# Layer norm, causal multi-head attention, parallel quantised feed-forward branch and residual sum

A Trainium2 kernel in raw Bass, and a series of changes to it. Each change is traced through the code, then its result is given.

The kernel takes 16 batches of 512 tokens by 256 channels, and a straight-line prelude is followed by a body that steps through four head groups of twelve slots per batch. The tensor engine forms scores in the three `SB_` banks and transposed scores in the three `STB` banks, and most of its other products (V, maxima, transposes, projection, feed-forward) take turns in the two `MBS` banks as `ORDER` numbers them. The vector engine takes row maxima and low parts, the scalar engine does the exponentials and most copies out of PSUM, and the gpsimd engine masks, quantises and adds. The sync queue, and in places the scalar queue, moves data between on-chip layouts by DMA. Each engine runs its own program, and handovers are semaphore counts, most of which rise with chunk or batch.

## The inputs

The reference program's inputs, by name, type and shape:

~~~text
L0_attn_x: float32 [16, 512, 256]
L0_attn_w_qkv: float32 [768, 256]
L0_attn_b_qkv: float32 [768]
L0_attn_w_proj: float32 [256, 256]
L0_attn_b_proj: float32 [256]
L0_attn_pos_independent: float32 [64, 2]
L0_ffn_kernel: bfloat16 [256, 256]
L0_ffn_input_scale: float32 [1]
L0_ffn_kernel_scale: float32 [1]
L0_ffn_bias: bfloat16 [256]
~~~

## The kernel

This version passes the check below. Parts that the changes do not touch are left out, as marked.

~~~python
import itertools
from contextlib import ExitStack
import numpy as np
import concourse.bass as bass
from concourse import mybir
P = 128
B, T, C = 16, 512, 256
H, HD = 16, 16
TT = T // P
CT = C // P
G = 4
HU = H // G
BASE = 2500
EPS = 1e-5
PAIRS = H // 2
ROWS = 4
SLOTS = 12
CHUNKS = 12
ROW = G * SLOTS
WJ = [T - P * j for j in range(TT)]
LAST_SLOT = [3, 7, 11]
QUERY_TILES = [(3,)] * 4 + [(2,)] * 4 + [(1, 0)] * 4
PV_AT = [(1, 0), (2, 3), (3, 3), (0, 0)]
PV_REST_AT = {0: (1, 3), 3: (0, 3)}
MT_AT, FIRST_MT_AT = [(0, 3), (1, 3), (2, 3), (3, 3)], (0, 2)
QK_AT = [(0, 6), (0, 9), (1, 6), (1, 9)]
V_AT = [(2, 6), (2, 9)]
FF_AT = [(2, 0), (2, 0)]
PJ_AT = [(3, 0), (3, 6)]
T_AT = (3, 9)
OUT_AT = 4
FIRST_MT_OUT_AT = (0, 3)
MAX_AT, FIRST_MAX_AT = 2, (0, 1)
QK_HI_AT, QK_LO_AT = [(0, 6), (0, 9), (1, 6), (1, 9)], [(0, 7), (0, 10), (1, 7), (1, 10)]
V_OUT_AT = [(2, 6), (2, 9)]
AH_AT = [(2, 2), (2, 3)]
FF_OUT_AT = [(2, 0), (2, 1)]
RESULT_AT = [(3, 1), (3, 6)]
NORM_AT = [(3, 1), (3, 3), (3, 4), (3, 6)]
XH_AT = [(3, 9), (3, 10)]
XL_AT = [(3, 9), (0, 2)]
INVERT_AT, LAST_INVERT_AT = (0, 8), (2, 11)
LAST_DENOMINATORS_AT, LAST_INVERSES_AT = (3, 7), (3, 9)
STATS_AT, AGGR_AT = [(1, 3), (1, 3), (1, 6), (1, 6)], (1, 7)
MAGIC_AT, FIRST_MAGIC_AT = [(2, 1), (2, 2), (2, 3)], [(0, 1), (0, 3), (0, 4)]
FIRST_CHUNKS = [0, 1, 4, 5, 8, 9, 2, 3, 6, 7, 10, 11]
KINDS = ("PV", "MT", "QK", "V", "FF", "PJ", "T")
ORDER = [(KINDS[kind], i) for _, kind, i in sorted((at, kind, i) for kind, ats in enumerate(
    (PV_AT, MT_AT, QK_AT, V_AT, FF_AT, PJ_AT, [T_AT, T_AT])) for i, at in enumerate(ats))]
assert len(ORDER) % 2 == 0
MISC_BANK = {job: n % 2 for n, job in enumerate(ORDER)}
MASKED = -1.0e30
LEAST = -3.0e38
Q_HI, K_HI = slice(0, 2), slice(0, 3, 2)
Q_LO, K_LO = 2, 1
# ... lines 56 to 62 left out
ALU = mybir.AluOpType
ACT = mybir.ActivationFunctionType
AX_X = mybir.AxisListType.X
AX_XY = mybir.AxisListType.XY
def due(jobs, g, k, lag=0):
    return [i for i, (jg, jk) in enumerate(jobs) if SLOTS * jg + jk == SLOTS * g + k - lag]
def position_tables():
# ... lines 70 to 76 left out
def build(nc, x, w_qkv, b_qkv, w_proj, b_proj, pos, ffn_w, s_in, s_k, ffn_b, feat_q, feat_k, out):
    with ExitStack() as ctx:
        def sb(name, shape, dt):
            return ctx.enter_context(nc.sbuf_tensor(name, shape, dt))
        def ps(name, shape):
            return ctx.enter_context(nc.psum_tensor(name, shape, F32))
        def sem(name):
            return ctx.enter_context(nc.semaphore(name))
        STK = sb("stacks", [P, PAIRS, 2, T], F32R)
        EXT = sb("low_features", [P, PAIRS // 2, 2, T], F32R)
        PROBS = sb("probs", [P, HU * (T + sum(WJ))], F32)
        X = sb("x_ring", [P, 4, TT, C], F32)
        XN = sb("xn", [P, TT, C], F32)
        XH = sb("xnT_hi", [P, CT, T], F32R)
        XL = sb("xnT_lo", [P, CT, T], F32R)
        QKP = sb("qk_parts", [P, 2, ROWS, 2, T], F32R)
        VA = sb("v_ones", [P, TT, H, HD, 2], F32)
        VS = sb("v_rows", [P, TT, C], F32)
        OT = sb("out_T", [P, T], F32)
        AS = sb("attn", [P, 2, CT, T], F32)
        DEN = sb("denominators", [P, T // 8], F32)
        RT = sb("last_inverses_T", [P, 2, TT * HU], F32)
        RTX = sb("last_inverses_T_wide", [P, 2, TT * HU, HD], F32)
        RDEN = sb("denominators_inv", [P, T // 8], F32)
        AH = sb("attn_hi", [P, CT, T], F32R)
        AL = sb("attn_lo", [P, CT, T], F32R)
        XB = sb("xnT_bf16", [P, CT, T], BF16)
        QZ = sb("quant_work", [P, 2, CT, T], F32)
        QT, QM = QZ[:, 0], QZ[:, 1]
        QE = XN[:, :, :].rearrange("p t c -> p (t c)").rearrange("p (a n) -> p a n", n=T)
        XQ = sb("xq", [P, CT, T], BF16)
        Y1 = XB[:, :, :].rearrange("p a n -> p (a n)").rearrange("p (t c) -> p t c", c=C)
        MX = sb("row_max", [P, 2, 72], F32)
        MTS = sb("neg_max_T", [HU * 2 * TT, 2, P], F32R)
        ST6 = sb("bn_six", [P, TT, 6], F32)
        MV = sb("mean_var", [P, TT, 2], F32)
        VE = sb("var_eps", [P, TT], F32)
        RSTD = sb("rstd", [P, TT], F32)
        NH = sb("neg_half", [P, TT], F32)
        NM = sb("neg_mean", [P, TT], F32)
        NMR = sb("neg_mean_rstd", [P, TT], F32)
        WH = sb("w_qkvT_hi", [P, CT, 3 * C], F32R)
        WL = sb("w_qkvT_lo", [P, CT, 3 * C], F32R)
        PH = sb("w_projT_hi", [P, CT, C], F32R)
        PL = sb("w_projT_lo", [P, CT, C], F32R)
        KQ = sb("ffn_w_q", [P, CT, C], BF16)
        IDF = sb("ident_f32", [P, P], F32)
        NID = sb("neg_ident_f32", [P, P], F32)
        CMQ = sb("causal_mask_q", [P, T], BF16)
        BQ = sb("b_qkv", [P, 6], F32)
        BP = sb("b_proj", [P, C], F32)
        BF = sb("b_ffn", [P, C], BF16)
        SC = sb("ffn_scales", [P, 5], F32)
        POS = sb("pos_col", [P, 1], F32)
        HEAD = sb("same_head", [P, P], F32)
        ROWC = sb("rows_of_head", [P, 4], F32)
        CSUM = sb("const_bias", [P, 2], F32)
        CPART = sb("const_bias_parts", [P, 5, 2], F32)
        CLO = sb("const_bias_hi", [P, 2], F32R)
        RB = QE
# ... lines 137 to 144 left out
        SB_ = [ps(f"score_{i}", [P, 512]) for i in "abc"]
        STB = [ps(f"scoreT_{i}", [P, 512]) for i in "abc"]
        MBS = [ps("misc_a", [P, 512]), ps("misc_b", [P, 512])]
# ... lines 148 to 242 left out
        def by_pairs(a):
            return a.rearrange("p (i j) -> p j i", j=4)
        def pair_rows(u):
            return slice(u % 4, P, 4)
        def head_rows(h):
            return slice(64 * (h % 2) + h // 2, 64 * (h % 2) + 64, 4)
# ... lines 249 to 260 left out
        def max_rows(g, h):
# ... lines 262 to 264 left out
            return STK[o + 11:o + 16:4, u, 0, :].bitcast(F32)
        def send_max(eng, g, heads=range(HU)):
            for h in heads:
                eng.dma_start(max_rows(g, h), MTS[2 * TT * h:2 * TT * h + 2 * TT, g % 2, :].bitcast(F32)) \
                    .then_inc(max_loaded[g], 16)
        def wait_alone(eng, always, *pairs):
            held = [(s, v if isinstance(v, int) else eng.compute_val(v)) for s, v in pairs]
            eng.wait_ge(*always)
            for s, v in held:
                eng.wait_ge(s, v)
        def send_attn(eng, b, g):
            r = 64 * (g % 2)
            eng.dma_start(attn_row(b)[r:r + HU * HD, g // 2, :], OT[0:P:2, :]).then_inc(ot_stored[g % 2], 16)
            eng.dma_start(DEN[32 * g:32 * g + 32, :], OT[1:P:2 * HD, :]).then_inc(den_loaded[g % 2], 16)
        def store_last(eng, t):
# ... lines 280 to 282 left out
        recips = nc.dram_tensor("recips", (H, T), F32, kind="Internal").ap()
# ... lines 284 to 288 left out
        @block.sync
        def _(sp):
            def load_x(b):
                sp.dma_start(x_slot(b), x[bass.ds(b, 1), :, :].rearrange("o (t p) c -> p (o t) c", p=P)) \
                    .then_inc(x_loaded, 16)
            def load_stack(b, g):
                for u in (2 * g, 2 * g + 1):
                    sp.dma_start(STK[:, u, :, :].bitcast(F32), QKP[pair_rows(u), u // 4, :, :, :].bitcast(F32)) \
                        .then_inc(stack_loaded[g], 16)
            def load_max(b, g):
                sp.wait_ge(mts_ready, 4 * b + g + 1)
                send_max(sp, g)
            def regroup(b, g, early):
                if g == 0 and not early:
                    wait_alone(sp, (w_loaded, 16), (al_ready, b), (rc_ready, b), (ot_ready, 4 * b + g + 1))
                else:
                    sp.wait_ge(ot_ready, 4 * b + g + 1)
                send_attn(sp, b, g)
            def store_recips(b):
                wait_alone(sp, (w_loaded, 16), (rc_ready, b + 1), (rb_loaded, 32 * (b + 1)))
                sp.dma_start(recips.rearrange("h (e j) -> (h e) j", e=8), RDEN[:, :]).then_inc(rc_stored, 16)
# ... lines 310 to 318 left out
            def first_heads_recips():
                sp.wait_ge(rc_ready, B)
                sp.wait_ge(rb_loaded, 32 * B)
                sp.dma_start(recips[0:8, :].rearrange("h (e j) -> (h e) j", e=8), RDEN[0:64, :]).then_inc(rc_stored, 16)
                sp.wait_ge(rc_stored, 16 * B)
                sp.wait_ge(div_done, B - 1)
                sp.dma_start(RB[:, 0, :], recips[0:8, :].unsqueeze(1).broadcast_to([8, HD, T])).then_inc(rb_loaded, 16)
# ... lines 326 to 335 left out
            sp.dma_start(SC[:, 1:2], s_k.partition_broadcast(P)).then_inc(small_loaded, 16)
            sp.dma_start(BP[:, :], b_proj.partition_broadcast(P)).then_inc(small_loaded, 16)
            sp.dma_start(BF[:, :], ffn_b.partition_broadcast(P)).then_inc(small_loaded, 16)
            sp.dma_start(wp_raw, w_proj.rearrange("(m p) c -> p m c", p=P)).then_inc(small_loaded, 16)
# ... lines 340 to 358 left out
            load_low_features(1)
            sp.wait_ge(mts_ready, 1)
            send_max(sp, 0, (0, 1))
            load_stack(0, 2)
# ... lines 363 to 366 left out
            def body(b, first, last, load):
                if not first:
                    sp.wait_ge(st_ready, ROW * b)
                load_stack(b, 3)
                if not first:
                    regroup(b - 1, 3, False)
                load_max(b, 1)
                if load:
                    if not first:
                        sp.wait_ge(out_stored, 16 * b)
                    sp.wait_ge(x_loaded, 16 * (b + 2))
                    load_x(b + 2)
                if not first:
                    store_recips(b - 1)
                if not last:
                    wait_alone(sp, (w_loaded, 16), (st_ready, ROW * b + SLOTS),
                               (ql_ready, 4 * (b + 1) + 2))
                    load_stack(b + 1, 0)
                if not first:
                    spread_recips(b - 1, last)
                load_max(b, 2)
                regroup(b, 0, first)
                if not last:
                    wait_alone(sp, (w_loaded, 16), (st_ready, ROW * b + 2 * SLOTS))
                    load_stack(b + 1, 1)
                load_max(b, 3)
                regroup(b, 1, first)
                if last:
                    first_heads_recips()
                if not last:
                    wait_alone(sp, (w_loaded, 16), (st_ready, ROW * b + 3 * SLOTS),
                               (ql_ready, 4 * (b + 1) + 4))
                    load_stack(b + 1, 2)
                if not last:
                    load_max(b + 1, 0)
                regroup(b, 2, first)
                if not first and not last:
                    store_out(b)
# ... lines 405 to 414 left out
        def _(pe):
# ... lines 416 to 433 left out
            def job_T(b, ct):
                if ct == 0:
                    pe.wait_ge(xn_ready, TT * (b + 1))
                bank = misc("T", ct, b - 2)
                for t in range(TT):
                    last = nc.tensor.transpose(bank[:, P * t:P * t + P], XN[:, t, P * ct:P * ct + P], IDF[:, :])
                last.then_inc(t_ready, 1)
# ... lines 441 to 447 left out
            def by_tokens(bank, i, ah, al, bh, bl):
# ... lines 449 to 452 left out
                return last
            def job_V(b, i):
                by_tokens(misc("V", i, b - 1), i, XH, XL, lambda ct: WH[:, ct, 2 * C:3 * C], lambda ct: WL[:, ct, 2 * C:3 * C]) \
                    .then_inc(v_ready, 1)
            def job_PJ(b, i):
                if i == 0:
                    pe.wait_ge(al_ready, b + 2)
                by_tokens(misc("PJ", i, b + 1), i, AH, AL, lambda ct: PH[:, ct, :], lambda ct: PL[:, ct, :]).then_inc(pj_ready, 1)
# ... lines 461 to 470 left out
            def job_MT(b, g):
                pe.wait_ge(mh_done, 4 * b + g + 1)
                bank = misc("MT", (g - 1) % G, b if g else b - 1)
                for part, ident in enumerate((IDF, NID)):
                    last = mm(bank[0:HU * 2 * TT, 0:P], MX[:, g % 2, 32 * part:32 * part + 32], ident[:, :],
                              start=(part == 0), stop=(part == 1))
                last.then_inc(mt_ready, 1)
            def scores(b, g, c, n=None):
                early = n is not None
                n = CHUNKS * g + c if n is None else n
                rows, u = rows_of(HU * g + (c % 4 ^ 1))
                if c == 0 and not early:
                    pe.wait_ge(stack_loaded[g], 32 * (b + 1))
                if n >= 3 or not early:
                    pe.wait_ge(max_done, ROW * b + n - 2)
                o = 0
                for qt in QUERY_TILES[c]:
                    w = P * (qt + 1)
                    last = mm(SB_[n % 3][:, o:o + w], STK[rows, u, 0, P * qt:P * qt + P], STK[rows, u, 1, 0:w],
                              start=True, stop=True)
                    o += w
                    if qt == QUERY_TILES[c][-1]:
                        last.then_inc(s_ready, 1)
                    yield
# ... lines 495 to 516 left out
            def in_turn(*streams):
                streams = list(streams)
                while streams:
                    streams = [x for x in streams if next(x, streams) is not streams]
            def pv(b, g, tiles, then):
                if 0 in tiles:
                    if g == 0:
                        pe.wait_ge(va_ready, b + 1)
                    misc("PV", g, b if g < 3 else b + 1)
                elif then and g < 3:
                    job_MT(*then)
                bank = misc_of("PV", g)
                for j in tiles:
                    pe.wait_ge(mask_done, 12 * b + 3 * g + min(j, 2) + 1)
                    for i in range(HU):
                        last = mm(bank[32 * i:32 * i + 32, P * j:T],
                                  VA[:, j, HU * g + i, :, :].rearrange("p d a -> p (d a)"),
                                  probs(g, j)[:, i, :], start=(j == 0), stop=(j == TT - 1))
                    if j == 0 and then:
                        job_MT(*then)
                if TT - 1 in tiles:
                    last.then_inc(pv_done, 1)
                if 0 not in tiles and then and g == 3:
                    job_MT(*then)
# ... lines 541 to 560 left out
            pe.wait_ge(feat_raw, 48)
            mm(STB[1][:, 0:2], HEAD[:, :], POS[:, 0:1].broadcast_to([P, 2]), start=True, stop=True).then_inc(csum_ready, 1)
            warm(8, STB[2])
            pe.wait_ge(setup_lo, 2)
# ... lines 565 to 578 left out
            def project_bias():
                pe.wait_ge(setup_lo, 4)
                pe.wait_ge(bq_scaled, 1)
                for ct in range(CT):
                    for i, w in enumerate((PH, PL)):
                        last = mm(STB[0][:, 0:C], BQ[:, 4 + ct:5 + ct].broadcast_to([P, P]), w[:, ct, :].bitcast(F32),
                                  start=(ct == 0 and i == 0), stop=(ct == CT - 1 and i == 1))
                last.then_inc(bp_ready, 1)
            def warm_halves(n):
                for _ in range(n):
                    for half, bank in ((slice(0, 64), STB[2]), (slice(64, P), STB[1])):
                        mm(bank[:, :], STK[half, 0, 1, 0:P], STK[half, 0, 0, :], start=True, stop=True)
            pe.wait_ge(first_pair, 16)
            for n, c in enumerate(FIRST_CHUNKS):
                if n == CHUNKS // 2:
                    pe.wait_ge(stack_loaded[0], 32)
                in_turn(scores(0, 0, c, n))
                warm_halves(1)
            for ct in range(CT):
                for m in range(2):
                    last = nc.tensor.transpose(STB[0][:, C * ct + P * m:C * ct + P * m + P], wp_raw[:, m, P * ct:P * ct + P],
                                               IDF[:, :])
            last.then_inc(setup_T, 1)
            warm_halves(2)
            pe.wait_ge(ident_steps, 8)
            job_MT(0, 0)
            for c in range(CHUNKS):
                in_turn(scores(0, 1, c))
                if c in (1, 3):
                    job_V(0, c // 2)
                elif c == 5:
                    for ct in range(CT):
                        job_T(1, ct)
                elif c == 7:
                    project_bias()
                else:
                    warm_halves(1)
            pe.wait_ge(consts_made, 4)
            pe.wait_ge(bp_made, 1)
            def last_denominators(g):
                pe.wait_ge(ot_ready, 4 * (B - 1) + g + 1)
                for t in range(TT):
                    o = HU * (TT * (g - 2) + t)
                    last = mm(SB_[2][:, o:o + HU], OT[:, P * t:P * t + P], IDF[:, 1:P:2 * HD], start=True, stop=True)
                last.then_inc(lt_ready, 1)
            def last_inverses(g):
                r = 64 * (g % 2)
                pe.wait_ge(lw_ready, g - 1)
                for t in range(TT):
                    last = mm(SB_[0][r:r + 64, P * t:P * t + P], RTX[:, g - 2, HU * t:HU * t + HU, :].rearrange("p h d -> p (h d)"),
                              IDF[:, :], start=True, stop=True)
                last.then_inc(ly_ready, 1)
            def body(b, first, last, more):
                if not first and not last:
                    for n in range(2):
                        job = [x for x in ORDER if MISC_BANK[x] == n][-1]
                        bank_read[n] = done(*job, b - 1)
                for g in range(G):
                    nb, ng = (b, g + 2) if g < 2 else (b + 1, g - 2)
                    ahead = not (last and g >= 2)
                    for k in range(SLOTS):
                        pb, pg = (b, g - 1) if g else (b - 1, 3)
                        if ahead:
                            in_turn(scores_T(b, g, k, first), scores(nb, ng, k))
                        else:
                            in_turn(scores_T(b, g, k, first))
                        if not (first and g == 0):
                            then = None if last and g == 3 else (b, g + 1) if g < 3 else (b + 1, 0)
                            if (g, k) == PV_AT[pg]:
                                pv(pb, pg, range(1) if pg in PV_REST_AT else range(TT), None if pg in PV_REST_AT else then)
                            if pg in PV_REST_AT and (g, k) == PV_REST_AT[pg]:
                                pv(pb, pg, range(1, TT), then)
                        if first and (g, k) == FIRST_MT_AT:
                            job_MT(b, 1)
                        if last and (g, k) == LAST_DENOMINATORS_AT:
                            pe.wait_ge(max_done, ROW * B)
                            last_denominators(2)
                        if last and (g, k) == LAST_INVERSES_AT:
                            last_inverses(2)
                        if not last:
                            for i in due(QK_AT, g, k):
                                job_QK(b + 1, i)
                            for i in due(V_AT, g, k):
                                job_V(b + 1, i)
                        for i in due(FF_AT, g, k):
                            job_FF(b, i)
                        if not first:
                            for i in due(PJ_AT, g, k):
                                job_PJ(b - 1, i)
                        if (g, k) == T_AT and more:
                            for i in range(CT):
                                job_T(b + 2, i)
            body(0, True, False, True)
            with pe.Fori(1, B - 2) as b:
                body(b, False, False, True)
            body(B - 2, False, False, False)
            body(B - 1, False, True, False)
            pv(B - 1, 3, range(TT), None)
            banks = STB + [MBS[1 - MISC_BANK["PV", 3]]]
            everything, first_half, last_half = (slice(0, P), 0), (slice(0, 64), 1), (slice(64, P), 1)
            def last_PJ(part, a, w, start=False, stop=False, signal=None):
                rows, ct = part
                for t in range(TT):
                    last = mm(banks[t][:, 0:C], a[rows, ct, P * t:P * t + P], w[rows, ct, :], start=start, stop=stop)
                    if signal is not None:
                        last.then_inc(signal, 1)
            pe.wait_ge(exp_done, ROW * B)
# ... lines 686 to 706 left out
        def _(act):
            A = nc.scalar.activation
# ... lines 709 to 712 left out
            for m in range(4):
                act.dma_start(BQ[:, m:m + 1], b_qkv[P * m:P * m + P].rearrange("(j i) -> i j", j=4),
                              allow_slow_non_contiguous=True).then_inc(bq_loaded, 16)
            def V_evac(b, i):
                act.wait_ge(v_ready, 2 * b + i + 1)
                if i == 0 and not (isinstance(b, int) and b == 0):
                    act.wait_ge(va_ready, b)
                A(VS[:, 2 * i:2 * i + 2, :], misc_of("V", i)[:, :].rearrange("p (t c) -> p t c", c=C), ACT.Copy).then_inc(vs_ready, 1)
            def XH_evac(b, ct):
                act.wait_ge(t_ready, 2 * b + ct + 1)
                A(XH[:, ct, :], misc_of("T", ct)[:, :], ACT.Copy).then_inc(xh_ready, 1)
# ... lines 724 to 731 left out
            def max_hi(b, g):
                act.wait_ge(max_done, ROW * b + CHUNKS * (g + 1))
                whole = MX[:, g % 2, 0:32].rearrange("p (h i t) -> p h i t", i=2, t=TT)[:, :, 1, :]
                both = MX[:, g % 2, :].rearrange("p (c n) -> p c n", c=2)[:, :, 0:32] \
                    .rearrange("p c (h i t) -> p c h i t", i=2, t=TT)[:, :, :, 0, :]
                A(both.bitcast(F32R), whole.unsqueeze(1).broadcast_to([P, 2, HU, TT]), ACT.Copy).then_inc(mh_done, 1)
            def max_T(b, g):
                act.wait_ge(mt_ready, 4 * b + g + 1)
                A(MTS[:, g % 2, :], misc_of("MT", (g - 1) % G)[0:HU * 2 * TT, 0:P], ACT.Copy, scale=-1.0).then_inc(mts_ready, 1)
            def normalise(b, t):
                if t == 0:
# ... lines 743 to 760 left out
            act.wait_ge(csum_ready, 1)
            A(CSUM[:, :], STB[1][:, 0:2], ACT.Copy).then_inc(csum_copied, 1)
            for ct in range(CT):
                act.wait_ge(xl_ready, ct + 1)
                XB_evac(0, ct)
            act.wait_ge(bq_scaled, 1)
            def first_QK_evac(m):
                act.wait_ge(qk_ready, m + 1)
                bias = [0, 2, 1, 3][m]
                A(qk_part(m, 0)[:, 0, :], misc_of("QK", m)[:, :], ACT.Identity, bias=BQ[:, bias:bias + 1]).then_inc(qh_ready, 1)
                act.wait_ge(qh_ready, m + 1)
                A(qk_part(m, 0)[:, 1, :], qk_part(m, 0)[:, 0, :].bitcast(F32), ACT.Copy).then_inc(qc_ready, 1)
            for m in (0, 1):
                first_QK_evac(m)
            act.wait_ge(setup_T, 3)
            A(WH[:, :, 2 * C:3 * C], SB_[2][:, :].rearrange("p (a c) -> p a c", c=C), ACT.Copy).then_inc(setup_hi, 1)
            for m in (2, 3):
                first_QK_evac(m)
            for t in range(TT):
                normalise(1, t)
            max_hi(0, 0)
            max_T(0, 0)
            act.wait_ge(mts_ready, 1)
            send_max(act, 0, (2, 3))
            act.wait_ge(setup_T, 4)
            A(PH[:, :, :], STB[0][:, :].rearrange("p (a c) -> p a c", c=C), ACT.Copy).then_inc(setup_hi, 1)
            for i in range(2):
                V_evac(0, i)
            act.wait_ge(qz_done, 1)
            for ct in range(CT):
                XH_evac(1, ct)
                XB_evac(1, ct)
            act.wait_ge(kq_made, 1)
            def out_T(b, g, skip_wait):
                act.wait_ge(pv_done, 4 * b + g + 1)
                if not skip_wait:
                    before = (g - 1) % 2, 16 * (2 * b + (g + 1) // 2)
                    act.wait_ge(ot_stored[before[0]], before[1])
                    act.wait_ge(den_loaded[before[0]], before[1])
                if g == 3 and isinstance(b, int) and b == B - 1:
                    act.wait_ge(lt_ready, 1)
                A(OT[:, :], misc_of("PV", g)[:, :], ACT.Copy).then_inc(ot_ready, 1)
# ... lines 803 to 807 left out
            def body(b, first, last, more):
                for g in range(G):
                    for k in range(SLOTS):
                        pb, pg = (b, g - 1) if g else (b - 1, 3)
                        if (g, k) == FIRST_MAX_AT if first and g == 0 else k == MAX_AT:
                            if not (last and g == 3):
                                max_hi(*((b, g + 1) if g < 3 else (b + 1, 0)))
                        if k == OUT_AT and not (first and g == 0):
                            if g == 0:
                                out_T(pb, pg, False)
                            if not (last and g == 3):
                                max_T(*((b, g + 1) if g < 3 else (b + 1, 0)))
                            if g > 0:
                                out_T(pb, pg, first and pg == 0)
                        act.wait_ge(st_ready, ROW * b + SLOTS * g + k + 1)
                        if first and (g, k) == (0, 4):
                            for i in range(2):
                                act.wait_ge(feat_loaded[i], 64)
                        w = WJ[k // 4] if k < 8 else WJ[2] + WJ[3]
                        A(probs_slot(g, k), STB[(SLOTS * g + k) % 3][:, 0:w], ACT.Exp).then_inc(exp_done, 1)
                        if first and (g, k) == FIRST_MT_OUT_AT:
                            max_T(b, 1)
                        if not last:
                            for i in due(QK_HI_AT, g, k):
                                QK_evac(b + 1, i)
                            for i in due(V_OUT_AT, g, k):
                                V_evac(b + 1, i)
                        if more:
                            for t in due(NORM_AT, g, k):
                                normalise(b + 2, t)
                            for i in due(XH_AT, g, k):
                                XH_evac(b + 2, i)
                                if i == 0:
                                    act.wait_ge(xy_ready, b + 1)
                                XB_evac(b + 2, i)
                        if not first:
                            for ct in due(AH_AT, g, k):
                                attn_hi(b - 1, ct)
                        for i in due(FF_OUT_AT, g, k):
                            act.wait_ge(ff_ready, 2 * b + i + 1)
                            if i == 0 and not last:
                                act.wait_ge(qz_done, b + 2)
                            A(Y1[:, 2 * i:2 * i + 2, :], misc_of("FF", i)[:, :].rearrange("p (t c) -> p t c", c=C),
                              ACT.Identity, scale=SC[:, 3:4]).then_inc(y1_ready, 1)
# ... lines 852 to 870 left out
        def _(dve):
            V = nc.vector
# ... lines 873 to 876 left out
            def aggregate(b):
# ... lines 878 to 880 left out
                for t in range(TT):
                    wait_alone(dve, (x_loaded, 16), (bn_done, 4 * b + t + 1))
                    V.bn_aggr(MV[:, t, :], ST6[:, t, :]).then_inc(mv_done, 1)
            def T_lo(b, ct):
                if isinstance(b, int) and b == 0:
                    dve.wait_ge(xh_ready, ct + 1)
                else:
                    dve.wait_ge(xb_ready, 2 * b + ct + 1)
                V.tensor_tensor(XL[:, ct, :], misc_of("T", ct)[:, :], XH[:, ct, :].bitcast(F32), ALU.subtract) \
                    .then_inc(xl_ready, 1)
            def QK_lo(b, m):
                bias = [0, 2, 1, 3][m]
                dve.wait_ge(qh_ready, 4 * b + m + 1)
                V.scalar_tensor_tensor(out=qk_part(m, 1), in0=misc_of("QK", m)[:, :], scalar=BQ[:, bias:bias + 1],
                                       in1=qk_part(m, 0)[:, 0, :].bitcast(F32), op0=ALU.add, op1=ALU.subtract) \
                    .then_inc(ql_ready, 1)
            def chunk_max(b, g, c, n=None):
                n, h, o = CHUNKS * g + c if n is None else n, c % 4 ^ 1, 0
                wait_alone(dve, (x_loaded, 16), (s_ready, ROW * b + n + 1))
# ... lines 900 to 906 left out
            def invert(b):
                for i in range(2):
                    dve.wait_ge(den_loaded[i], 32 * (b + 1))
                V.reciprocal(RDEN[:, :], DEN[:, :]).then_inc(rc_ready, 1)
            def result(b, i):
                dve.wait_ge(pj_ready, 2 * b + i + 3)
                dve.wait_ge(xy_ready, b + 1)
                xs = x_slot(b + 4)[:, 2 * i:2 * i + 2, :]
                V.tensor_tensor(xs, misc_of("PJ", i)[:, :].rearrange("p (t c) -> p t c", c=C), xs, ALU.add) \
                    .then_inc(out_ready, 1)
# ... lines 917 to 979 left out
            dve.wait_ge(kq_step, 3)
            V.tensor_scalar(ke.bitcast(I32), kt.bitcast(I32), 0x7F800000, None, ALU.bitwise_and).then_inc(kq_step, 1)
            dve.wait_ge(kq_step, 4)
            V.scalar_tensor_tensor(out=km, in0=ke, scalar=E4_LEAST, in1=km, op0=ALU.max, op1=ALU.mult) \
                .then_inc(kq_step, 1)
            for c in range(CHUNKS):
                chunk_max(0, 1, c)
                if c == 4:
                    dve.wait_ge(setup_hi, 4)
                    V.tensor_tensor(PL[:, :, :], STB[0][:, :].rearrange("p (a c) -> p a c", c=C), PH[:, :, :].bitcast(F32),
                                    ALU.subtract).then_inc(setup_lo, 1)
                if c in (8, 10):
                    T_lo(1, c // 2 - 4)
                if c == 9:
                    dve.wait_ge(bp_ready, 1)
                    V.tensor_tensor(BP[:, :], STB[0][:, 0:C], BP[:, :], ALU.add).then_inc(bp_made, 1)
            def invert_last(g):
                dve.wait_ge(lt_ready, g - 1)
                o = HU * TT * (g - 2)
                V.reciprocal(RT[:, g - 2, :], SB_[2][:, o:o + HU * TT]).then_inc(li_ready, 1)
                dve.wait_ge(li_ready, g - 1)
                V.tensor_copy(RTX[:, g - 2, :, :], RT[:, g - 2, :].unsqueeze(2).broadcast_to([P, TT * HU, HD])).then_inc(lw_ready, 1)
            def body(b, first, last, more):
                for g in range(G):
                    nb, ng = (b, g + 2) if g < 2 else (b + 1, g - 2)
                    ahead = not (last and g >= 2)
                    for k in range(SLOTS):
                        if ahead:
                            chunk_max(nb, ng, k)
                        if not last:
                            for i in due(XL_AT, g, k):
                                if not (first and g == 0) and (g < 3 or more):
                                    T_lo(b + 1 if g < 3 else b + 2, i)
                            for i in due(QK_LO_AT, g, k):
                                QK_lo(b + 1, i)
                        if not first:
                            for i in due(RESULT_AT, g, k):
                                result(b - 1, i)
                        if (g, k) == INVERT_AT and not first:
                            invert(b - 1)
                        if last and (g, k) == LAST_INVERT_AT:
                            for i in range(2):
                                dve.wait_ge(den_loaded[i], 32 * B - 16)
                            V.reciprocal(RDEN[0:64, :], DEN[0:64, :]).then_inc(rc_ready, 1)
                        if last and (g, k) == LAST_INVERSES_AT:
                            invert_last(2)
                        if more:
                            for t in due(STATS_AT, g, k):
                                stats(b + 2, t)
                            if (g, k) == AGGR_AT:
                                aggregate(b + 2)
                        if first:
                            for part in due(FIRST_MAGIC_AT, g, k):
                                quant_magic(0, part)
                        if not last:
                            for part in due(MAGIC_AT, g, k):
                                quant_magic(b + 1, part)
# ... lines 1037 to 1042 left out
            def last_lo(n, rows, ct):
                dve.wait_ge(ah_ready, 2 * B - 1 + n)
                V.tensor_tensor(AL[rows, ct, :], at[rows, ct, :], AH[rows, ct, :].bitcast(F32), ALU.subtract).then_inc(al_ready, 1)
            first_half, last_half = slice(0, 64), slice(64, P)
            dve.wait_ge(rb_loaded, 32 * B + 16)
            dve.wait_ge(ot_stored[0], 32 * B)
            dve.wait_ge(ot_stored[1], 32 * B - 16)
            V.tensor_tensor(at[:, 0, :], at[:, 0, :], RB[:, 0, :], ALU.mult).then_inc(div_done, 1)
            dve.wait_ge(ly_ready, 1)
            V.tensor_tensor(at[first_half, 1, :], at[first_half, 1, :], SB_[0][first_half, :], ALU.mult).then_inc(div_done, 1)
            last_lo(0, slice(0, P), 0)
            invert_last(3)
            last_lo(1, first_half, 1)
            dve.wait_ge(lc_ready, 1)
            dve.wait_ge(ly_ready, 2)
            V.tensor_tensor(at[last_half, 1, :], at[last_half, 1, :], SB_[0][last_half, :], ALU.mult).then_inc(div_done, 1)
            last_lo(2, last_half, 1)
            dve.wait_ge(xy_ready, B)
            for t in range(TT):
                dve.wait_ge(pj_ready, 2 * B + t + 1)
                xs = x_slot(B - 1)[:, t, :]
                V.tensor_tensor(xs, (STB + [MBS[1 - MISC_BANK["PV", 3]]])[t][:, 0:C], xs, ALU.add).then_inc(out_ready, 1)
        @block.gpsimd
        def _(pool):
            GP = nc.gpsimd
            def rstd(b):
                if isinstance(b, int) and b == 0:
                    pool.wait_ge(mv_done, 4)
                else:
                    wait_alone(pool, (ident_steps, 3), (mv_done, 4 * b + 4), (nmr_done, b))
                GP.tensor_scalar(VE[:, :], MV[:, :, 1], 1.0, EPS, ALU.mult, ALU.add).then_inc(ve_done, 1)
                pool.wait_ge(ve_done, b + 1)
                GP.tensor_tensor(RSTD[:, :], VE[:, :], NH[:, :], ALU.pow).then_inc(rstd_done, 1)
                GP.tensor_scalar(NM[:, :], MV[:, :, 0], -1.0, 0.0, ALU.mult, ALU.add).then_inc(nm_done, 1)
                pool.wait_ge(nm_done, b + 1)
                pool.wait_ge(rstd_done, b + 1)
                GP.tensor_tensor(NMR[:, :], NM[:, :], RSTD[:, :], ALU.mult).then_inc(nmr_done, 1)
            def quant_scale(b):
# ... lines 1081 to 1086 left out
                wait_alone(pool, (ident_steps, 3), (qz_done, b + 1))
                GP.tensor_scalar(QM, QM, 0.0, E4_MAGIC, ALU.mult, ALU.add).then_inc(qk_magic, 1)
            def quant_round(b):
                pool.wait_ge(qm_done, 2 * (b + 1))
                GP.tensor_tensor(QT, QT, QM, ALU.add).then_inc(qr_done, 1)
            def quant_write(b):
                pool.wait_ge(qr_done, b + 1)
# ... lines 1094 to 1102 left out
            def ffn_bias(b):
                pool.wait_ge(y1_ready, 2 * (b + 1))
                GP.tensor_tensor(Y1[:, :, :], Y1[:, :, :], BF[:, :].unsqueeze(1).broadcast_to([P, TT, C]),
                                 ALU.add).then_inc(y2_ready, 1)
            def add_ffn(b):
                pool.wait_ge(y2_ready, b + 1)
                pool.wait_ge(xp_ready, b + 1)
                xs = x_slot(b + 4)
                GP.tensor_tensor(xs, xs, Y1[:, :, :], ALU.add).then_inc(xy_ready, 1)
            def add_bias(b):
                pool.wait_ge(xn_ready, TT * (b + 1))
                pool.wait_ge(bp_made, 1)
                xs = x_slot(b)
                GP.tensor_tensor(xs, xs, BP[:, :].unsqueeze(1).broadcast_to([P, TT, C]), ALU.add) \
                    .then_inc(xp_ready, 1)
            def v_beside_ones(b):
# ... lines 1119 to 1122 left out
                GP.tensor_scalar(VA[:, :, :, :, 0].rearrange("p t h d -> p (t h d)"), VS[:, :, :].rearrange("p t c -> p (t c)"),
                                 1.0, 0.0, ALU.mult, ALU.add).then_inc(va_ready, 1)
            def divide(b):
                at = attn_row(b)
# ... lines 1127 to 1134 left out
            def const_rows():
# ... lines 1136 to 1138 left out
                pool.wait_ge(rows_made, 1)
                GP.tensor_tensor(q, row(0, T), row(1, T), ALU.add).then_inc(const_made, 1)
                GP.tensor_tensor(CPART[:, 0, :], row(2, 2), row(3, 2), ALU.add).then_inc(cpart_step, 1)
                pool.wait_ge(csum_copied, 1)
                GP.tensor_tensor(CPART[:, 1, :], CSUM[:, :], row(0, 2), ALU.mult).then_inc(cpart_step, 1)
# ... lines 1144 to 1146 left out
                GP.tensor_tensor(CPART[:, 3, :], CPART[:, 2, :], CLO[:, :].bitcast(F32), ALU.subtract).then_inc(cpart_step, 1)
                GP.tensor_tensor(CPART[:, 4, :], CPART[:, 1, :], CPART[:, 0, :], ALU.add).then_inc(cpart_step, 1)
                pool.wait_ge(cpart_step, 6)
                GP.tensor_tensor(k, CPART[:, 3, 0:1].broadcast_to([P, T]), CPART[:, 4, 0:1].broadcast_to([P, T]), ALU.add) \
# ... lines 1151 to 1184 left out
            pool.wait_ge(kq_step, 2)
            GP.tensor_scalar(km, km, 0.0, E4_MAGIC, ALU.mult, ALU.add).then_inc(kq_step, 1)
            pool.wait_ge(kq_step, 5)
            GP.tensor_tensor(kt, kt, km, ALU.add).then_inc(kq_step, 1)
            pool.wait_ge(kq_step, 6)
            GP.tensor_tensor(KQ[:, :, :].rearrange("p a c -> p (a c)"), kt, km, ALU.subtract).then_inc(kq_made, 1)
            pool.wait_ge(kq_made, 1)
            v_beside_ones(0)
            def body(b, first, last, more):
                for g in range(G):
                    if g == 0:
                        quant_round(b)
                    if g == 1 and not last:
                        quant_scale(b + 1)
                    if g == 2 and more:
                        rstd(b + 2)
                    if g == 3:
                        add_bias(b)
                    mask(b, g, 0)
                    if g == 0:
                        quant_write(b)
                        if not first:
                            v_beside_ones(b)
                    if g == 2 and not first:
                        attn_parts(b - 1)
                    if g == 3:
                        add_ffn(b)
                    mask(b, g, 1)
                    if g == 2:
                        ffn_bias(b)
                    if g == 1 and not first:
                        divide(b - 1)
                    mask(b, g, 2)
# ... lines 1218 to 1223 left out
_INS = ["L0_attn_x", "L0_attn_w_qkv", "L0_attn_b_qkv", "L0_attn_w_proj", "L0_attn_b_proj",
        "L0_attn_pos_independent", "L0_ffn_kernel", "L0_ffn_input_scale", "L0_ffn_kernel_scale", "L0_ffn_bias"]
def kernel(**inputs):
# ... lines 1227 to 1232 left out
    def give(name, a):
        arrays[name] = a
        args.append(nc.dram_tensor(name, a.shape, _mybir.dt.from_np(a.dtype), kind="ExternalInput").ap())
# ... lines 1236 to 1239 left out
    args.append(nc.dram_tensor("out", (B, T, C), F32, kind="ExternalOutput").ap())
# ... lines 1241 to 1244 left out
~~~

## The check

Each version is built for the chip and then run in the instruction-level simulator with its race detector on. The run must end, and the outputs must be finite and agree with the reference within bounds. A version can fail by a data race (a PSUM bank conflict among them), a semaphore race, a deadlock, NaN or inf, wrong values, a read of memory that it has not written, or a refusal by the build. The simulator fills memory that was never written with NaN and refuses most reads of bytes that still belong to an earlier tile.

## Change 1, to the kernel above

~~~diff
--- before.py
+++ after.py
@@ -588,6 +588,7 @@
                 for _ in range(n):
                     for half, bank in ((slice(0, 64), STB[2]), (slice(64, P), STB[1])):
                         mm(bank[:, :], STK[half, 0, 1, 0:P], STK[half, 0, 0, :], start=True, stop=True)
+            job_V(0, 0)
             pe.wait_ge(first_pair, 16)
             for n, c in enumerate(FIRST_CHUNKS):
                 if n == CHUNKS // 2:
~~~

A `job_V(0, 0)` call is added before the wait on `first_pair`, and the later calls for chunks 1 and 3 stay. Two things are to be checked: whether `job_MT(0, 0)` can get its misc bank while `V_evac(0, 0)` stands behind `max_T(0, 0)`, and whether each count of `v_ready` that `V_evac` waits for still stands for the product it reads.

`MISC_BANK` alternates over `ORDER`: `("V", 0)` is job 12 and `("MT", 3)` is job 16, both in `MBS[0]`. `job_MT(0, 0)` takes index `(g - 1) % G` = 3, so it wants the bank that the new `job_V(0, 0)` has filled. `bank_read` hands a bank on by the read of the job that last held it, here `V_evac(0, 0)`, which raises `vs_ready` to 1. On the scalar queue, a strict FIFO, that call stands behind `max_T(0, 0)` and the `PH` copy. `max_T(0, 0)` waits for `mt_ready` 1, which `job_MT(0, 0)` raises. The tensor engine stands with `vs_ready` 0 of 1, the scalar engine with `mt_ready` 0 of 1, and neither can move.

Each `job_V` adds one to `v_ready`, and batch 0 now has three calls. `V_evac(0, 1)` waits for 2, which the repeated `job_V(0, 0)` would supply before `job_V(0, 1)` has written `MBS[1]`. That second fault lies in the chunk loop behind `job_MT(0, 0)`, so the circle is met first.

Verdict: it deadlocks.

Result: the version deadlocked.

~~~text
DeadlockException: Deadlock detected!
simulate(): machine quiescent with 18 timeline(s) still parked — deadlock:
  Core 0: PE waits for ACT, ACT waits for PE.
  The program has branches, so an instruction said to be still to come may never run.
  Core 0: PE is stuck at I-596 (Matmult, kernel.py:475): v_rows_written (Sem179) is 0 and must be >= 1. ACT I-2777 (Activation, kernel.py:721) would add 1, but comes 4 instructions after I-2770, where ACT is stuck; 7 more instructions would add to it.
  Core 0: ACT is stuck at I-2770 (Activation, kernel.py:741): max_T_in_psum (Sem154) is 0 and must be >= 1. PE I-597 (Matmult, kernel.py:475) would add 1, but comes 1 instruction after I-596, where PE is stuck; 15 mo
~~~

## Change 2, to the kernel above

~~~diff
--- before.py
+++ after.py
@@ -782,10 +782,9 @@
             max_T(0, 0)
             act.wait_ge(mts_ready, 1)
             send_max(act, 0, (2, 3))
+            V_evac(0, 0)
             act.wait_ge(setup_T, 4)
             A(PH[:, :, :], STB[0][:, :].rearrange("p (a c) -> p a c", c=C), ACT.Copy).then_inc(setup_hi, 1)
-            for i in range(2):
-                V_evac(0, i)
             act.wait_ge(qz_done, 1)
             for ct in range(CT):
                 XH_evac(1, ct)
~~~

The scalar engine's prelude now calls `V_evac(0, 0)` before the copy into `PH`, and the loop that called `V_evac` for both halves is removed. Two things are to be checked: whether the wait on `v_ready` ahead of the `PH` copy can be met without `setup_hi` reaching 4, and whether every batch 0 reader of `VS` and waiter on `vs_ready` gets what it needs.

`V_evac(0, 0)` waits for `v_ready` 1 from `job_V(0, 0)`, issued after `scores(0, 1, 1)`. There n = 13 asks for `max_done` 11, while `max_hi(0, 0)`, earlier on the scalar queue, has already waited for 12. The vector engine's `dve.wait_ge(setup_hi, 4)` stands only after `chunk_max(0, 1, 4)`. The first wait is met, and the `PH` copy follows.

`V_evac(0, i)` writes `VS[:, 2 * i:2 * i + 2, :]` and adds one to `vs_ready`. With `i` = 1 gone, the count stays at 1 and `v_beside_ones(0)` lacks half of `VS`. `("V", 1)` is job 13 and `("T", 1)` job 19 of `ORDER`, both in `MBS[1]`. `job_V(0, 1)` fills that bank after chunk 3, so `job_T(1, 1)` after chunk 5 needs `vs_ready` 2. The scalar engine passes `XH_evac(1, 0)` and stops at `XH_evac(1, 1)`, which needs `t_ready` 4 and has 3; the missing one is `job_T(1, 1)`'s. The next `V_evac` is in `body`, behind that wait. The circle is closed, and `chunk_max(0, 1, 6)` stands at `s_ready` 18 of 19.

Verdict: it deadlocks.

Result: the version deadlocked.

~~~text
DeadlockException: Deadlock detected!
simulate(): machine quiescent with 27 timeline(s) still parked — deadlock:
  core 0 I-2770: parked on SemWait { wait: SyncWait { sync_type: semaphore, id: 135, ant_name: Some("xnT_in_psum"), wait_mode: sem_ge_imm, wait_value: Some(4), wait_reg: None }, receive_overhead_ns: 8 }
  core 0 I-2771: parked on DeviceAcquire { device: Engine { engine: Activation, component: WAIT_STAGE }, role: OTHER, parts: DeviceParts { mask: 65535, mode: 0 } }
  core 0 I-2773: parked on DeviceAcquire { device: Engine { engine: Activation, component: WAIT_STAGE }, role: OTHER, parts: DeviceParts { mask: 65535, mode: 0 } }
  core 0 I-3786: parked on SemWait { wait: SyncWait { sync_type: semaphore, id: 151, ant_name: Some("scores_in_psum"), wait_mode: sem_ge_imm, wait_value: Some(19), wait_reg: None }, receive_overhead_ns: 7 }
[cut]
~~~

## Change 3, to the kernel above

~~~diff
--- before.py
+++ after.py
@@ -988,8 +988,8 @@
                     dve.wait_ge(setup_hi, 4)
                     V.tensor_tensor(PL[:, :, :], STB[0][:, :].rearrange("p (a c) -> p a c", c=C), PH[:, :, :].bitcast(F32),
                                     ALU.subtract).then_inc(setup_lo, 1)
-                if c in (8, 10):
-                    T_lo(1, c // 2 - 4)
+                if c in (6, 7):
+                    T_lo(1, c - 6)
                 if c == 9:
                     dve.wait_ge(bp_ready, 1)
                     V.tensor_tensor(BP[:, :], STB[0][:, 0:C], BP[:, :], ALU.add).then_inc(bp_made, 1)
~~~

In the vector engine's prelude, `T_lo(1, 0)` and `T_lo(1, 1)` move from chunks 8 and 10 of the `chunk_max(0, 1, c)` loop to chunks 6 and 7. Two things are to be checked: whether `xb_ready` can reach 3 and 4 without any `chunk_max` that now follows, and whether every batch 0 reader of `XL` has finished before `T_lo` overwrites it.

`chunk_max(0, 1, 6)` waits for `s_ready` 19, raised by `scores(0, 1, 6)`, which the tensor engine issues after both `job_T(1, ct)` calls. That score, n = 18, needs `max_done` 16, met by `chunk_max(0, 1, 3)`. The `job_T` banks are freed by `V_evac(0, 0)` and `V_evac(0, 1)`, whose products follow chunks 1 and 3. The scalar queue then needs `qz_done` 1, for batch 0's quantising, which takes no row maximum, and `t_ready` 3 and 4 from those transposes. `XB_evac` brings `xb_ready` to 3 and 4. No `chunk_max` from 7 on is needed for the first count, nor from 8 on for the second, and `bp_made` is awaited by the tensor engine only after its loop.

Batch 0's `XL` is read by its query and key products, made before the scores that use them, and by `job_V(0, 0)` and `job_V(0, 1)`. All precede `job_T(1, 0)`. The Trainium skill's page "TensorE: Matmul & The Clock Gate" says matmuls complete in program order, so `t_ready` 3 implies that these reads are over. `XH_evac(1, 0)` waits for it, and `T_lo` writes only behind that.

Verdict: it passes the check.

Result: the version passed the check.
